# A change to a kernel

A Trainium2 kernel in raw Bass. Each change is traced through the code before it is run; then its result is given, and at the end why.

## The inputs

From the reference program:

~~~python
kernel_name = 'mk_audio_tower_d1_tok_aud1d1024_r4_db41bc'
~~~

The reference program's inputs, by name, type and shape:

~~~text
x: float32 [16, 2048]
L0_tok_W_h: float32 [32, 1024]
L0_tok_b_h: float32 [1024]
L0_tok_W_o: float32 [1024, 256]
L0_tok_b_o: float32 [256]
L0_tok_W_r: float32 [32, 256]
L0_tok_b_r: float32 [256]
L0_attn_ln_gamma: float32 [256]
L0_attn_ln_beta: float32 [256]
L0_attn_W_qkv: float32 [256, 768]
L0_attn_b_qkv: float32 [768]
L0_attn_W_proj: float32 [256, 256]
L0_attn_b_proj: float32 [256]
L0_ffn_clip_x: float32 [1]
L0_ffn_clip_down: float32 [1]
L0_ffn_w_gate: float32 [704, 256]
L0_ffn_w_up: float32 [704, 256]
L0_ffn_w_down: float32 [256, 704]
~~~

## The kernel

This version passes the check below. Parts that the changes do not touch are left out, as marked.

~~~python
from contextlib import ExitStack
import concourse.bass as bass
from concourse import mybir
F32 = mybir.dt.float32
F32R = mybir.dt.float32r
BF16 = mybir.dt.bfloat16
ALU = mybir.AluOpType
ACT = mybir.ActivationFunctionType
AX = mybir.AxisListType
P = 128
MAGIC = 12582912.0
QMAX = 127.0
EPS = 1e-5
TINY = 1.1754944e-38
TB = 2
GB = 4
LO_ON_VECTOR = (2, 5, 7)
def met(eng, sem):
    eng.wait_ge(sem, 1)
def ge(eng, sem, n):
    if not isinstance(n, int) or n > 0:
        eng.wait_ge(sem, n)
def audio_tower(nc, x, W_h, b_h, W_o, b_o, W_r, b_r, ln_gamma, ln_beta, W_qkv, b_qkv, W_proj, b_proj,
                clip_x, clip_down, w_gate, w_up, w_down, out):
    NB, L = x.shape
    NTOK, D = out.shape[1], out.shape[2]
    TL = L // NTOK
    DIN, MID = W_h.shape
    FF = w_gate.shape[0]
    DH = 16
    H = D // DH
    SCALE = float(DH) ** -0.5
    TG = NB // TB
    TT = TB * NTOK
    NG = NB // GB
    GT = GB * NTOK
    MC = MID // P
    KC = D // P
    FC = -(-FF // P)
    FL = FF - (FC - 1) * P
    FP = FC * P
    V1 = DH + 1
    WIN = 4 * DH
    BH = 64 // DH
    NCOL = MC + 2 * KC + 4
    assert NTOK == P and DIN == 32 and TL == 16 and D == 2 * P and H == 16 and GT == 512 and NB == 16
    with ExitStack() as ctx:
        top = nc.sbuf_base
        def sb(name, shape, dt=F32):
            return ctx.enter_context(nc.sbuf_tensor(name, shape, dt))
        def sem(name):
            return ctx.enter_context(nc.semaphore(name))
        bank = [ctx.enter_context(nc.psum_tensor(f"bank{i}", [P, 512], F32)) for i in range(8)]
# ... lines 54 to 79 left out
        xabs = sb("xabs", [P, NB])
        habs = sb("habs", [P, NG, FC])
        red = sb("red", [P, 2])
        g_max = sb("g_max", [1, 2])
# ... lines 84 to 86 left out
        def at(offset, name, shape, dt=F32):
            n = mybir.dt.size(dt)
            for s in shape[1:]:
                n *= s
            return nc.alloc_sbuf_tensor_at(name, shape, dt, offset=offset), offset + (n + 31) // 32 * 32
# ... lines 92 to 95 left out
        end_a = o
        hid_hi = [None, None]
        hid_lo = [None, None]
        pair_at = [end_a, None, None]
        for i in range(2):
            hid_hi[i], o = at(pair_at[i], f"hid_hi{i}", [P, MC, TT], F32R)
# ... lines 102 to 104 left out
        xm_all, o = at(o, "xm_all", [P, NB * NTOK], F32R)
        xm = [None, None]
        for i in range(2):
            xm[i], o = at(o, f"xm{i}", [P, TT], F32R)
# ... lines 109 to 114 left out
        gamma = cols[:, MC:MC + KC]
        beta = cols[:, MC + KC:MC + 2 * KC]
        bqk_raw = cols[:, MC + 2 * KC:NCOL]
        wo_hi, o = at(o, "wo_hi", [P, MC, D], F32R)
# ... lines 119 to 135 left out
        wo_raw, o = at(end_a - P * 64 - P * 48, "wo_raw", [P, MC, D])
        wq_raw, o = at(o, "wq_raw", [P, KC, 3 * D])
        assert o <= end_a
        qk = [None, None]
        k_hi = [None, None]
        qk_hi = [None, None]
        qk_lo = [None, None]
        km_hi = [None, None]
        km_lo = [None, None]
        for i in range(2):
            qk[i], o = at(pair_at[i], f"qk{i}", [P, 2 * KC, NTOK])
            k_hi[i], o = at(o, f"k_hi{i}", [P, KC, NTOK], F32R)
            qk_hi[i], o = at(o, f"qk_hi{i}", [P, KC, NTOK], F32R)
            qk_lo[i], o = at(o, f"qk_lo{i}", [P, 2 * KC, NTOK], F32R)
            km_hi[i], o = at(o, f"km_hi{i}", [P, KC, BH, NTOK], F32R)
            km_lo[i], o = at(o, f"km_lo{i}", [P, KC, BH, NTOK], F32R)
            assert o <= pair_at[i + 1]
        xn2, o = at(rest, "xn2", [P, NB, D])
        end_xn2 = o
        prob, o = at(o, "prob", [P, 4, BH, NTOK])
        prob_T, o = at(o, "prob_T", [P, 4, BH * NTOK])
        row_max, o = at(o, "row_max", [P, 4, BH])
        row_sum, o = at(o, "row_sum", [P, H])
        row_rcp, o = at(o, "row_rcp", [P, H])
        cx, o = at(o, "cx", [P, H, DH])
        cx_T, o = at(o, "cx_T", [P, KC, NTOK])
        assert o <= nc.sbuf_usable_end
        hT, o = at(base, "hT", [P, FC, NB * NTOK])
        assert o <= rest
        xi_f, o = at(end_xn2, "xi_f", [P, GB, D])
        xi_c, o = at(o, "xi_c", [P, GB, D], BF16)
        xi, o = at(o, "xi", [P, GB, D], BF16)
        xq_T, o = at(o, "xq_T", [P, KC, NB * NTOK], BF16)
        sg = [None] * 3
        for i in range(3):
            sg[i], o = at(o, f"sg{i}", [P, GT])
        up, y_at = at(o, "up", [P, GT])
        o = y_at
        hi_f = [None, None]
        for i in range(2):
            hi_f[i], o = at(o, f"hi_f{i}", [P, FC, TT])
        hi_c, o = at(o, "hi_c", [P, FC, TT], BF16)
        y, o = at(o, "y", [P, NB, D])
        assert o <= nc.sbuf_usable_end
        hq, o = at(end_xn2, "hq", [P, FC, NB * NTOK], BF16)
        assert o <= y_at
        assert o <= nc.sbuf_usable_end
        ld_x = sem("ld_x")
        ld_wh = sem("ld_wh")
        ld_wr = sem("ld_wr")
        ld_cols = sem("ld_cols")
        cols_ready = sem("cols_ready")
        cols_done = sem("cols_done")
        ld_wo = sem("ld_wo")
        ld_rows = sem("ld_rows")
        ld_wq = sem("ld_wq")
        ld_wp = sem("ld_wp")
        ld_ffn = sem("ld_ffn")
        ld_clip = sem("ld_clip")
        zeroed = sem("zeroed")
        consts = sem("consts")
        x_split = sem("x_split")
        xT_ready = sem("xT_ready")
        xm_all_done = sem("xm_all_done")
        w_split = sem("w_split")
        bias_ready = sem("bias_ready")
        bias_done = sem("bias_done")
        beta_done = sem("beta_done")
        orow_done = sem("orow_done")
        sig_done = sem("sig_done")
        table_done = sem("table_done")
        xm_done = sem("xm_done")
        hid_ready = sem("hid_ready")
        silu_done = sem("silu_done")
        hi_done = sem("hi_done")
        lo_vec = sem("lo_vec")
        lo_pool = sem("lo_pool")
        wo_done = sem("wo_done")
        h_done = sem("h_done")
# ... lines 215 to 266 left out
        hT_done = sem("hT_done")
        hT_pool = sem("hT_pool")
        habs_done = sem("habs_done")
        hi_f_done = sem("hi_f_done")
        hi_c_done = sem("hi_c_done")
# ... lines 272 to 276 left out
        def row(v):
            return v.rearrange("(a d) -> a d", a=1).broadcast_to([P, v.shape[0]])
        def flat(ap):
            return ap.rearrange("p a b -> p (a b)")
        HALF = MC // 2
        LO_POOL = [m for m in range(MC) if m not in LO_ON_VECTOR]
        PAIRS = FC
        assert PAIRS == TG - 2 and KC == 2
        ON_POOL = 1
        ON_VECTOR = [c for c in range(FC) if c % 3 != ON_POOL]
        UP_BANK = (4, 6, 7)
        assert FC == 6
        NV, NP_ = len(LO_ON_VECTOR), len(LO_POOL)
        block = ctx.enter_context(nc.Block())
        @block.sync
        def _(sp):
# ... lines 293 to 296 left out
            for i in range(4):
                sp.dma_start(wr_raw[DIN * i:DIN * (i + 1), :], W_r).then_inc(ld_wr, 16)
            sp.dma_start(wq_raw[:], W_qkv.rearrange("(k p) n -> p k n", p=P)).then_inc(ld_wq, 16)
            sp.dma_start(bv_raw[:], row(b_qkv[2 * D:3 * D])).then_inc(ld_wq, 16)
            sp.dma_start(bo_row[:], row(b_o)).then_inc(ld_rows, 16)
            sp.dma_start(br_row[:], row(b_r)).then_inc(ld_rows, 16)
# ... lines 303 to 313 left out
            def load(b, p):
                ge(sp, km_done, 2 * BH * (b - 1))
                sp.dma_start(qk[p][:], qk_all[:, :, bass.ds(b * NTOK, NTOK)]).then_inc(ld_att[p], 16)
            sp.wait_ge(qk_done, 4)
            sp.wait_ge(wo_done, NB - TB)
# ... lines 319 to 325 left out
            with sp.Fori(0, TG) as g:
                sp.wait_ge(y_done, TB * (g + 1))
                sp.dma_start(out[bass.ds(g * TB, TB), :, :].rearrange("b n d -> n b d"), y[:, bass.ds(g * TB, TB), :])\
                    .then_inc(st_out, 16)
            sp.wait_ge(st_out, 16 * TG)
        @block.scalar
        def _(act):
# ... lines 333 to 339 left out
            for i in range(NG):
                act.wait_ge(xT_ready, i + 1)
                act.activation(xm_all[:, i * GT:(i + 1) * GT], bank[2 + i][:], ACT.Copy).then_inc(xm_all_done, 1)
            act.wait_ge(cols_done, 1)
            def silus(g, ms):
                for m in ms:
                    act.wait_ge(hid_ready, MC * g + m + 1)
                    if m in LO_ON_VECTOR:
                        ge(act, lo_vec, NV * (g - 1) + LO_ON_VECTOR.index(m) + 1)
                    else:
                        ge(act, lo_pool, NP_ * (g - 1) + LO_POOL.index(m) + 1)
                    act.activation(hid[:, m, :], bank[m % 2][:, 0:TT], ACT.Silu, bias=bh[:, m:m + 1])\
                        .then_inc(silu_done, 1)
            def tokens(g, p):
                ge(act, wo_done, TB * (g - 1))
                act.activation(xm[p][:], xm_all[:, bass.ds(g * TT, TT)], ACT.Copy).then_inc(xm_done, 1)
            def xT_out(g):
                act.wait_ge(xnT_ready, g + 1)
                act.activation(flat(xT_hi[:]), bank[4][:], ACT.Copy).then_inc(xTh_done, 1)
            def qk_out(g, js=range(4)):
                for j in js:
                    act.wait_ge(qkv_ready, 5 * g + j + 1)
                    act.activation(qk_all[:, j, bass.ds(g * TT, TT)], bank[5 + j % 2][:, 0:TT], ACT.Identity,
                                   bias=bqk[:, j:j + 1]).then_inc(qk_done, 1)
            def step(g, p, first=False):
                silus(g + 1, range(HALF))
                tokens(g + 1, 1 - p)
                if not first:
                    xT_out(g - 1)
                silus(g + 1, range(HALF, MC))
                if not first:
                    qk_out(g - 1)
            silus(0, range(MC))
            tokens(0, 0)
            step(0, 0, first=True)
            act.wait_ge(bias_done, 2)
            with act.Fori(1, TG - 2, 2) as g:
# ... lines 377 to 380 left out
            def w_out(i):
                act.wait_ge(wT_ready, i + 1)
                n = 1024 if i != 4 else 512
                dst = flat_g[:, 1024 * i:1024 * i + n] if i < 3 else flat_d[:, 1024 * (i - 3):1024 * (i - 3) + n]
                act.activation(dst, bank[i % 2][:].bitcast(BF16)[:, 0:n], ACT.Copy).then_inc(wT_done, 1)
# ... lines 386 to 394 left out
            def exps(b, u):
                t = 4 * b + u
                act.wait_ge(sub_done, t + 1)
                act.activation(prob[:, u, :, :], prob[:, u, :, :], ACT.Exp, scale=SCALE).then_inc(exp_done, 1)
            def prob_out(b, u):
                t = 4 * b + u
                act.wait_ge(pT_ready, t + 1)
                ge(act, pv_done, t - 3)
                act.activation(prob_T[:, u, :], bank[4 + u % 2][:], ACT.Copy).then_inc(pT_done, 1)
            def cx_out(b):
                act.wait_ge(cxT_ready, b + 1)
                ge(act, proj_done, b)
                act.activation(flat(cx_T[:]), bank[7][:, 0:D], ACT.Copy).then_inc(cxT_done, 1)
            def attend(b, first=False, last=False):
                prob_out(b, 0)
                prob_out(b, 1)
                if not first:
                    cx_out(b - 1)
                    exps(b, 2)
                    exps(b, 3)
                prob_out(b, 2)
                if not last:
                    exps(b + 1, 0)
                prob_out(b, 3)
                if not last:
                    exps(b + 1, 1)
            act.activation(table_use[:, 1:2], ones[:, 0:1], ACT.Exp).then_inc(table_done, 1)
            for u in range(4):
                exps(0, u)
                qk_out(TG - 1, (u,))
            attend(0, first=True)
            attend(1)
            with act.Fori(2, NB - 2, 2) as b:
                attend(b)
                attend(b + 1)
            attend(NB - 2)
            attend(NB - 1, last=True)
            cx_out(NB - 1)
            act.wait_ge(ld_clip, 32)
            act.activation(clip_sig[:], clips[:], ACT.Exp, scale=-1.0).then_inc(sig_done, 1)
            act.activation(table_use[:, 2:3], ones[:, 0:1], ACT.Silu).then_inc(table_done, 1)
            def x_round(g):
                ge(act, xi_c_done, g)
                act.activation(flat(xi_f[:]), xn2[:, bass.ds(g * GB, GB), :].rearrange("p a b -> p (a b)"),
                               ACT.Copy, bias=MAGIC, scale=qsc[:, 0, 1:2]).then_inc(xi_f_done, 1)
            def x_out(g):
                act.wait_ge(xiT_ready, g + 1)
                act.activation(xq_T[:, :, bass.ds(g * GT, GT)],
                               bank[0][:].bitcast(BF16).rearrange("p (k n) -> p k n", k=KC), ACT.Copy).then_inc(xq_done, 1)
            def gates(g, ahead=True):
                for c in range(FC):
                    if ahead and c == 2:
                        x_round(g + 1)
                    if ahead and c == 5:
                        x_out(g + 1)
                    slot = c % 3
                    act.wait_ge(gate_ready, FC * g + c + 1)
                    if slot == ON_POOL:
                        ge(act, hT_pool, 2 * g + c // 3)
                    else:
                        ge(act, hT_done, 4 * g + ON_VECTOR.index(c) - 1)
                    act.activation(sg[slot][:], bank[1 + slot][:], ACT.Silu, scale=gu_scale[:, 0, c:c + 1])\
                        .then_inc(sg_done, 1)
                    if slot == ON_POOL:
                        act.wait_ge(up_ready, FC * g + c + 1)
                        act.activation(up[:], bank[UP_BANK[slot]][:], ACT.Copy, scale=gu_scale[:, 1, c:c + 1])\
                            .then_inc(up_done, 1)
            act.wait_ge(g_step, 4)
            x_round(0)
            x_out(0)
            act.wait_ge(scale_done, 1)
            gates(0)
            with act.Fori(1, NG - 1) as g:
                gates(g)
            gates(NG - 1, ahead=False)
            act.wait_ge(g_step, 8)
            def h_round(g, p):
                ge(act, hi_c_done, g - 1)
                act.activation(hi_f[p][:], hT[:, :, bass.ds(g * TT, TT)], ACT.Copy, bias=MAGIC, scale=qsc[:, 1, 1:2])\
                    .then_inc(hi_f_done, 1)
            h_round(0, 0)
            h_round(1, 1)
            with act.Fori(1, TG // 2) as i:
                h_round(2 * i, 0)
                h_round(2 * i + 1, 1)
        @block.gpsimd
        def _(pool):
            pool.memset(ident[:], 0.0).then_inc(consts, 1)
            pool.memset(ones[:], 1.0).then_inc(consts, 1)
            pool.memset(minus_half[:], -0.5).then_inc(consts, 1)
            for s in range(4):
# ... lines 486 to 492 left out
            pool.tensor_copy(ident_bf[:], ident[:]).then_inc(consts, 1)
            pool.wait_ge(ld_wq, 32)
            pool.wait_ge(cols_done, 1)
            for k in range(KC):
                pool.tensor_scalar(beta_wide[:, k, :], ones[:], beta[:, k:k + 1], 1.0, ALU.mult, ALU.mult)\
                    .then_inc(beta_done, 1)
            pool.wait_ge(ld_rows, 32)
            pool.tensor_tensor(bo_row[:], bo_row[:], br_row[:], ALU.add).then_inc(orow_done, 1)
            def lows(g, ms, p):
                for m in ms:
                    if m in LO_POOL:
                        pool.wait_ge(hi_done, MC * g + m + 1)
                        pool.tensor_tensor(hid_lo[p][:, m, :], hid[:, m, :], hid_hi[p][:, m, :].bitcast(F32),
                                           ALU.subtract).then_inc(lo_pool, 1)
            def token_root(g, b):
                pool.wait_ge(var_done, TB * g + b + 1)
                ge(pool, xn_done, TB * (g - 1) + b + 1)
                pool.tensor_tensor(rstd[:, b:b + 1], var2[:, b:b + 1], minus_half[:, 0:1], ALU.pow)\
                    .then_inc(rstd_done, 1)
            def step(g, p):
                lows(g + 1, range(HALF), 1 - p)
                token_root(g, 0)
                lows(g + 1, range(HALF, MC), 1 - p)
                token_root(g, 1)
            lows(0, range(MC), 0)
# ... lines 518 to 521 left out
            def row_parts(b, p, turn):
# ... lines 523 to 526 left out
                q, k = (qk[p][:, i:i + KC, :] for i in (0, KC))
                pool.tensor_scalar(qk_hi[p][:], q, 1.0, 1.0, ALU.mult, ALU.mult).then_inc(qk_hi_done, 1)
                pool.tensor_scalar(k_hi[p][:], k, 1.0, 1.0, ALU.mult, ALU.mult).then_inc(qk_hi_done, 1)
                pool.wait_ge(qk_hi_done, 2 * b + 2)
                pool.tensor_tensor(qk_lo[p][:, KC:2 * KC, :], k, k_hi[p][:].bitcast(F32), ALU.subtract)\
# ... lines 532 to 535 left out
                for m in range(BH):
                    for km, raw in ((km_hi, k_hi[p][:]), (km_lo, qk_lo[p][:, KC:2 * KC, :])):
                        pool.tensor_scalar(km[p][:, :, m, :], raw.bitcast(F32), head_mask[:, m:m + 1], 1.0,
                                           ALU.mult, ALU.mult).then_inc(km_done, 1)
            def root(b, p):
                pool.wait_ge(var2_done, b + 1)
                ge(pool, xn2_done, b - 1)
                pool.tensor_tensor(rstd[:, p:p + 1], var2[:, p:p + 1], minus_half[:, 0:1], ALU.pow)\
                    .then_inc(rstd2_done, 1)
# ... lines 545 to 563 left out
            def products(g):
                for c in range(ON_POOL, FC, 3):
                    met(pool, consts)
                    pool.wait_ge(sg_done, FC * g + c + 1)
                    pool.wait_ge(up_done, 2 * g + c // 3 + 1)
                    pool.tensor_tensor(hT[:, c, bass.ds(g * GT, GT)], up[:], sg[ON_POOL][:], ALU.mult)\
                        .then_inc(hT_pool, 1)
            with pool.Fori(0, NG) as g:
# ... lines 572 to 577 left out
        def _(dve):
# ... lines 579 to 585 left out
            for i, (ld, w, raw) in enumerate(((ld_wh, wh, wh_raw), (ld_wr, wr, wr_raw))):
# ... lines 587 to 590 left out
                if i == 0:
                    dve.wait_ge(cols_ready, 1)
                    dve.tensor_copy(cols[:], bank[6][:, 0:NCOL]).then_inc(cols_done, 1)
            dve.wait_ge(ld_wo, 16)
            dve.tensor_copy(wo_hi[:], wo_raw[:]).then_inc(w_split, 1)
            dve.wait_ge(w_split, 5)
            dve.tensor_tensor(wo_lo[:], wo_raw[:], wo_hi[:].bitcast(F32), ALU.subtract).then_inc(w_split, 1)
            def split(g, ms, p):
                for m in ms:
                    dve.wait_ge(silu_done, MC * g + m + 1)
                    ge(dve, wo_done, TB * (g - 1))
                    dve.tensor_copy(hid_hi[p][:, m, :], hid[:, m, :]).then_inc(hi_done, 1)
                    if m in LO_ON_VECTOR:
                        dve.wait_ge(hi_done, MC * g + m + 1)
                        dve.tensor_tensor(hid_lo[p][:, m, :], hid[:, m, :], hid_hi[p][:, m, :].bitcast(F32),
                                          ALU.subtract).then_inc(lo_vec, 1)
            def xT_rest(g):
                dve.wait_ge(xTh_done, g + 1)
                dve.tensor_tensor(flat(xT_lo[:]), bank[4][:], flat(xT_hi[:]).bitcast(F32), ALU.subtract)\
                    .then_inc(xTl_done, 1)
            def v_out(g):
                dve.wait_ge(qkv_ready, 5 * g + 5)
                dve.tensor_tensor(v_all[:, bass.ds(g * TB, TB), :, 0:DH],
                                  bank[7][:].rearrange("p (b h d) -> p b h d", b=TB, h=H),
                                  bv_row[:].rearrange("p (a h d) -> p a h d", a=1, h=H).broadcast_to([P, TB, H, DH]),
                                  ALU.add).then_inc(v_done, 1)
            def normalise(g, b):
                dve.wait_ge(rstd_done, TB * g + b + 1)
                ge(dve, xnT_ready, g)
                dve.tensor_scalar(xn[:, b, :], h[:, g * TB + b, :], mv[:, b, 0:1], rstd[:, b:b + 1],
                                  ALU.subtract, ALU.mult).then_inc(xn_done, 1)
            def stream(g, b):
                n = TB * g + b + 1
                dve.wait_ge(wo_done, n)
                ge(dve, xn_done, n - TB)
                dve.tensor_tensor(h[:, g * TB + b, :], bank[2 + b][:, 0:D], bo_row[:], ALU.add).then_inc(h_done, 1)
                met(dve, cols_done)
                dve.wait_ge(h_done, n)
                dve.bn_stats(stats[:], h[:, g * TB + b, :]).then_inc(st_done, 1)
                met(dve, cols_done)
                dve.wait_ge(st_done, n)
                dve.bn_aggr(mv[:, b, :], stats[:]).then_inc(mv_done, 1)
                dve.wait_ge(mv_done, n)
                dve.tensor_scalar(var2[:, b:b + 1], mv[:, b, 1:2], 1.0 + EPS, EPS * EPS, ALU.mult, ALU.add)\
                    .then_inc(var_done, 1)
            def quantise(raw, q, at, c, n):
                k = bass.ds(c + at, 2)
                raw, q = raw[:, bass.ds(c, 2), :], q[:, bass.ds(c, 2), :]
                dve.tensor_reduce(w_max[:, k], raw, AX.X, ALU.max, apply_absolute_value=True).then_inc(wq_step, 1)
                dve.wait_ge(wq_step, KC + 4 * n + 1)
                dve.tensor_scalar(w_scale[:, k], w_max[:, k], 1.0 / QMAX, TINY, ALU.mult, ALU.max).then_inc(wq_step, 1)
                dve.wait_ge(wq_step, KC + 4 * n + 2)
                dve.reciprocal(w_inv[:, k], w_scale[:, k]).then_inc(wq_step, 1)
                dve.wait_ge(wq_step, KC + 4 * n + 3)
                dve.tensor_tensor(raw, raw, w_inv[:, k].rearrange("p (c a) -> p c a", a=1)
                                  .broadcast_to([P, 2, raw.shape[2]]), ALU.mult).then_inc(wq_step, 1)
                dve.wait_ge(wq_step, KC + 4 * n + 4)
                dve.tensor_scalar(q, raw, MAGIC, MAGIC, ALU.add, ALU.subtract).then_inc(w_int, 1)
            def step(g, p):
                split(g + 1, range(HALF), 1 - p)
                stream(g, 0)
                xT_rest(g - 1)
                split(g + 1, range(HALF, MC), 1 - p)
                normalise(g, 0)
                stream(g, 1)
                normalise(g, 1)
                quantise(wg_raw, wg_q, 0, 2 * (g - 1), g - 1)
                v_out(g - 1)
            split(0, range(MC), 0)
            split(1, range(HALF), 1)
            dve.wait_ge(ld_wq, 32)
            dve.wait_ge(cols_done, 1)
            for k in range(KC):
                ins = dve.tensor_scalar(wq_hi[:, k, :], wq_raw[:, k, :], gamma[:, k:k + 1], None, ALU.mult)
                ins.then_inc(wq_step, 1)
            for k in range(KC):
                dve.wait_ge(wq_step, k + 1)
                ins = dve.scalar_tensor_tensor(wq_lo[:, k, :], wq_raw[:, k, :], gamma[:, k:k + 1],
                                               wq_hi[:, k, :].bitcast(F32), ALU.mult, ALU.subtract)
            ins.then_inc(w_split, 1)
            dve.wait_ge(bias_ready, 2)
            dve.tensor_tensor(bqk[:], bank[6][:, 0:4], bqk_raw[:], ALU.add).then_inc(bias_done, 1)
            dve.tensor_tensor(bv_row[:], bank[7][:, 0:D], bv_raw[:], ALU.add).then_inc(bias_done, 1)
            dve.wait_ge(consts, 8)
            for m in range(BH):
                dve.tensor_reduce(head_mask[:, m:m + 1],
                                  ident[:].rearrange("p (j m d) -> p m j d", m=BH, d=DH)[:, m, :, :],
                                  AX.XY, ALU.add).then_inc(bias_done, 1)
            dve.wait_ge(w_split, 7)
            dve.memset(v_all[:, :, :, DH:V1], 1.0).then_inc(v_done, 1)
            dve.memset(v_flat[:, NB * H * V1:], 0.0).then_inc(bias_done, 1)
            dve.wait_ge(bias_done, 3 + BH)
            dve.wait_ge(v_done, 1)
            dve.wait_ge(orow_done, 1)
            stream(0, 0)
            split(1, range(HALF, MC), 1)
            normalise(0, 0)
            stream(0, 1)
            normalise(0, 1)
            dve.wait_ge(ld_ffn, 80)
            dve.wait_ge(zeroed, 2)
            with dve.Fori(1, TG - 2, 2) as g:
                step(g, 1)
                step(g + 1, 0)
            quantise(wd_raw, wd_q, 2 * FC, 0, PAIRS)
            for k in range(KC):
                dve.tensor_scalar(wd_diag[:, k, :], ident[:], w_scale[:, 2 * FC + k:2 * FC + k + 1], None, ALU.mult)\
                    .then_inc(w_int, 1)
            stream(TG - 1, 0)
            xT_rest(TG - 2)
            normalise(TG - 1, 0)
            stream(TG - 1, 1)
            normalise(TG - 1, 1)
            v_out(TG - 2)
            xT_rest(TG - 1)
            def soften(b, u):
                t = 4 * b + u
                s = bank[u][:].rearrange("p (n k) -> p n k", n=BH)
                dve.wait_ge(scores_ready, 2 * b + u // 2 + 1)
                dve.tensor_reduce(row_max[:, u, :], s, AX.X, ALU.max).then_inc(max_done, 1)
                ge(dve, pT_ready, t - 3)
                dve.wait_ge(max_done, t + 1)
                dve.tensor_tensor(prob[:, u, :, :], s, row_max[:, u, :].rearrange("p (n a) -> p n a", a=1)
                                  .broadcast_to([P, BH, NTOK]), ALU.subtract).then_inc(sub_done, 1)
            def context(b):
                dve.wait_ge(pv_done, 4 * b + 4)
                c = bank[6][:, 0:H * V1].rearrange("p (h d) -> p h d", h=H)
                dve.tensor_scalar_max(row_sum[:].rearrange("p (h a) -> p h a", a=1), c[:, :, DH:V1], 1e-12)\
                    .then_inc(sum_done, 1)
                dve.wait_ge(sum_done, b + 1)
                dve.reciprocal(row_rcp[:], row_sum[:]).then_inc(rcp_done, 1)
                dve.wait_ge(rcp_done, b + 1)
                ge(dve, cxT_ready, b)
                dve.tensor_tensor(cx[:], c[:, :, 0:DH], row_rcp[:].rearrange("p (h a) -> p h a", a=1)
                                  .broadcast_to([P, H, DH]), ALU.mult).then_inc(cx_done, 1)
            def stream2(b, p):
                dve.wait_ge(proj_done, b + 1)
                dve.wait_ge(hb_done, b + 1)
                dve.tensor_tensor(h[:, b, :], bank[7][:, D:2 * D], h[:, b, :], ALU.add).then_inc(h2_done, 1)
                met(dve, cols_done)
                dve.wait_ge(h2_done, b + 1)
                dve.bn_stats(stats[:], h[:, b, :]).then_inc(st2_done, 1)
                met(dve, cols_done)
                dve.wait_ge(st2_done, b + 1)
                dve.bn_aggr(mv[:, p, :], stats[:]).then_inc(mv2_done, 1)
                dve.wait_ge(mv2_done, b + 1)
                dve.tensor_scalar(var2[:, p:p + 1], mv[:, p, 1:2], EPS, None, ALU.add).then_inc(var2_done, 1)
            def normalise2(b, p):
                dve.wait_ge(rstd2_done, b + 1)
                dve.tensor_scalar(xn2[:, b, :], h[:, b, :], mv[:, p, 0:1], rstd[:, p:p + 1],
                                  ALU.subtract, ALU.mult).then_inc(xn2_done, 1)
                dve.wait_ge(xn2_done, b + 1)
                dve.tensor_reduce(xabs[:, bass.ds(b, 1)], xn2[:, b, :], AX.X, ALU.max, apply_absolute_value=True)\
                    .then_inc(xabs_done, 1)
            def attend(b, p, first=False, second=False, last=False):
                if not first:
                    context(b - 1)
                    soften(b, 2)
                    soften(b, 3)
                if not first and not second:
                    normalise2(b - 2, p)
                if not last:
                    soften(b + 1, 0)
                    soften(b + 1, 1)
                if not first:
                    stream2(b - 1, 1 - p)
            for u in range(4):
                soften(0, u)
            v_out(TG - 1)
            attend(0, 0, first=True)
            attend(1, 1, second=True)
            with dve.Fori(2, NB - 2, 2) as b:
                attend(b, 0)
                attend(b + 1, 1)
            attend(NB - 2, 0)
            attend(NB - 1, 1, last=True)
            context(NB - 1)
            normalise2(NB - 2, 0)
            stream2(NB - 1, 1)
            normalise2(NB - 1, 1)
            def whole_scale(w, source):
                n = 4 * w
                dve.tensor_reduce(red[:, w:w + 1], source, AX.X, ALU.max).then_inc(g_step, 1)
                dve.wait_ge(g_pe, 2 * w + 1)
                dve.tensor_reduce(g_max[:, w:w + 1], bank[5][0:1, 0:P], AX.X, ALU.max).then_inc(g_step, 1)
                dve.wait_ge(g_pe, 2 * w + 2)
                dve.tensor_scalar(qsc[:, w, 0:1], bank[5][:, 0:1], clip_sig[:, w:w + 1], 1.0 / QMAX,
                                  ALU.mult, ALU.mult).then_inc(g_step, 1)
                dve.wait_ge(g_step, n + 3)
                dve.reciprocal(qsc[:, w, 1:2], qsc[:, w, 0:1]).then_inc(g_step, 1)
            dve.wait_ge(sig_done, 1)
            dve.tensor_scalar(clip_sig[:], clip_sig[:], 1.0, None, ALU.add).then_inc(sig_done, 1)
            dve.wait_ge(sig_done, 2)
            dve.reciprocal(clip_sig[:], clip_sig[:]).then_inc(sig_done, 1)
            dve.wait_ge(sig_done, 3)
            dve.wait_ge(xabs_done, NB)
            whole_scale(0, xabs[:])
            dve.tensor_scalar(gu_scale[:].rearrange("p t c -> p (t c)"), w_scale[:, 0:2 * FC], qsc[:, 0, 0:1], None,
                              ALU.mult).then_inc(scale_done, 1)
            def x_quantise(g):
                dve.wait_ge(xi_f_done, g + 1)
                dve.tensor_scalar(xi_c[:], xi_f[:], MAGIC, -QMAX - 1.0, ALU.subtract, ALU.max).then_inc(xi_c_done, 1)
                dve.wait_ge(xi_c_done, g + 1)
                ge(dve, xiT_ready, g)
                dve.tensor_scalar(xi[:], xi_c[:], QMAX, None, ALU.min).then_inc(xi_done, 1)
            def product(g, c):
                n = 4 * g + ON_VECTOR.index(c)
                dve.wait_ge(sg_done, FC * g + c + 1)
                dve.wait_ge(up_ready, FC * g + c + 1)
                dve.scalar_tensor_tensor(hT[:, c, bass.ds(g * GT, GT)], bank[UP_BANK[c % 3]][:],
                                         gu_scale[:, 1, c:c + 1], sg[c % 3][:], ALU.mult, ALU.mult).then_inc(hT_done, 1)
            def largest(g, c):
                if c % 3 == ON_POOL:
                    dve.wait_ge(hT_pool, 2 * g + c // 3 + 1)
                else:
                    dve.wait_ge(hT_done, 4 * g + ON_VECTOR.index(c) + 1)
                dve.tensor_reduce(habs[:, g, c:c + 1], hT[:, c, bass.ds(g * GT, GT)], AX.X, ALU.max,
                                  apply_absolute_value=True).then_inc(habs_done, 1)
            def gated(g, ahead=True):
                product(g, 0)
                product(g, 2)
                largest(g, 0)
                if ahead:
                    x_quantise(g + 1)
                product(g, 3)
                largest(g, 1)
                largest(g, 2)
                product(g, 5)
                largest(g, 3)
                largest(g, 4)
                largest(g, 5)
            dve.wait_ge(scale_done, 1)
            x_quantise(0)
            gated(0)
            with dve.Fori(1, NG - 1) as g:
                gated(g)
            gated(NG - 1, ahead=False)
            dve.wait_ge(habs_done, NG * FC)
            whole_scale(1, habs[:].rearrange("p g c -> p (g c)"))
            dve.wait_ge(wT_done, 6)
            dve.tensor_scalar(out_scale[:], down_scale[:], qsc[:, 1, 0:1], None, ALU.mult).then_inc(scale_done, 1)
            dve.wait_ge(scale_done, 2)
            def h_round(g, p):
                dve.wait_ge(hi_f_done, g + 1)
                ge(dve, hq_done, g)
                dve.tensor_scalar(hi_c[:], hi_f[p][:], MAGIC, -QMAX - 1.0, ALU.subtract, ALU.max).then_inc(hi_c_done, 1)
            def h_clip(g):
                dve.wait_ge(hi_c_done, g + 1)
                dve.tensor_scalar(hq[:, :, bass.ds(g * TT, TT)], hi_c[:], QMAX, None, ALU.min).then_inc(hq_done, 1)
            def scale_out(g, p):
                for b in range(TB):
                    dve.wait_ge(down_ready, TB * g + b + 1)
                    dve.tensor_tensor(y[:, g * TB + b, :], bank[2 * p + b][:, 0:D], out_scale[:], ALU.mult).then_inc(y_mul, 1)
            def out_pair(i, last=False):
                for p in range(2):
                    if not last:
                        h_round(2 * i + 2 + p, p)
                        h_clip(2 * i + 2 + p)
                    scale_out(2 * i + p, p)
            for p in range(2):
                h_round(p, p)
                h_clip(p)
            out_pair(0)
            with dve.Fori(1, TG // 2 - 1) as i:
                out_pair(i)
            out_pair(TG // 2 - 1, last=True)
        @block.tensor
        def _(pe):
# ... lines 859 to 867 left out
            def hidden(g, m):
                ge(pe, silu_done, MC * g + m - 1)
                pe.matmul(bank[m % 2][:, 0:TT], wh[:, m * P:(m + 1) * P], xm_all[:, bass.ds(g * TT, TT)],
                          start=True, stop=True).then_inc(hid_ready, 1)
            def token_out(g, b, p, ahead=True):
                o, tok = bank[2 + b][:, 0:D], slice(b * P, (b + 1) * P)
                if b == 0:
                    pe.wait_ge(xm_done, g + 1)
                ge(pe, h_done, TB * (g - 1) + b + 1)
                pe.matmul(o, xm[p][:, tok], wr[:], start=True, stop=False)
                for m in range(MC):
                    if b == 0:
                        pe.wait_ge(hi_done, MC * g + m + 1)
                    pe.matmul(o, hid_hi[p][:, m, tok], wo_hi[:, m, :], start=False, stop=False)
                    pe.matmul(o, hid_hi[p][:, m, tok], wo_lo[:, m, :], start=False, stop=False)
                    if ahead and m in (1, 4, 7):
                        hidden(g + 1, HALF * b + m // 3)
                for m in range(MC):
                    if b == 0 and m in LO_ON_VECTOR:
                        pe.wait_ge(lo_vec, NV * g + LO_ON_VECTOR.index(m) + 1)
                    elif b == 0:
                        pe.wait_ge(lo_pool, NP_ * g + LO_POOL.index(m) + 1)
                    ins = pe.matmul(o, hid_lo[p][:, m, tok], wo_hi[:, m, :], start=False, stop=(m == MC - 1))
                    if m == MC - 1:
                        ins.then_inc(wo_done, 1)
                    if ahead and m == 5:
                        hidden(g + 1, HALF * b + 3)
            def turn_stream(g):
                pe.wait_ge(xn_done, TB * (g + 1))
                for k in range(KC):
                    for b in range(TB):
                        i = k * TB + b
                        ins = pe.transpose(bank[4][:, i * P:(i + 1) * P], xn[:, b, k * P:(k + 1) * P], ident[:])
                ins.then_inc(xnT_ready, 1)
            def qkv(g):
                pe.wait_ge(xTh_done, g + 1)
                for j in range(4):
                    if j >= 2:
                        pe.wait_ge(qk_done, 4 * g + j - 1)
                    cols = slice(j * P, (j + 1) * P)
                    o = bank[5 + j % 2][:, 0:TT]
                    for k in range(KC):
                        pe.matmul(o, wq_hi[:, k, cols], xT_hi[:, k, :], start=(k == 0), stop=False)
                        pe.matmul(o, wq_lo[:, k, cols], xT_hi[:, k, :], start=False, stop=False)
                    if j == 0:
                        pe.wait_ge(xTl_done, g + 1)
                    for k in range(KC):
                        ins = pe.matmul(o, wq_hi[:, k, cols], xT_lo[:, k, :], start=False, stop=(k == KC - 1))
                    ins.then_inc(qkv_ready, 1)
                pe.wait_ge(v_done, g + 1)
                for b in range(TB):
                    o, tok = bank[7][:, b * D:(b + 1) * D], slice(b * P, (b + 1) * P)
                    n = 0
                    for k in range(KC):
                        for xa, wa in ((xT_hi, wq_hi), (xT_hi, wq_lo), (xT_lo, wq_hi)):
                            ins = pe.matmul(o, xa[:, k, tok], wa[:, k, 2 * D:3 * D], start=(n == 0), stop=(n == 5))
                            n += 1
                ins.then_inc(qkv_ready, 1)
                pe.wait_ge(qk_done, 4 * g + 4)
            def step(g, p):
                token_out(g, 0, p)
                turn_stream(g - 1)
                token_out(g, 1, p)
                qkv(g - 1)
            pe.wait_ge(w_split, 2)
            pe.wait_ge(xm_all_done, 1)
            for m in range(MC):
                hidden(0, m)
                if m == HALF:
                    pe.wait_ge(cols_done, 1)
                    pe.wait_ge(ld_wq, 32)
                if m >= HALF:
                    j = m - HALF
                    for k in range(KC):
                        ins = pe.matmul(bank[6][:, j:j + 1], wq_raw[:, k, j * P:(j + 1) * P], beta[:, k:k + 1],
                                        start=(k == 0), stop=(k == KC - 1))
            ins.then_inc(bias_ready, 1)
            pe.wait_ge(beta_done, KC)
            for k in range(KC):
                ins = pe.matmul(bank[7][:, 0:D], beta_wide[:, k, :], wq_raw[:, k, 2 * D:3 * D],
                                start=(k == 0), stop=(k == KC - 1))
            ins.then_inc(bias_ready, 1)
            pe.wait_ge(xm_all_done, NG)
            pe.wait_ge(w_split, 6)
            token_out(0, 0, 0)
            token_out(0, 1, 0)
            pe.wait_ge(bias_done, 2)
            pe.wait_ge(w_split, 7)
            with pe.Fori(1, TG - 2, 2) as g:
                step(g, 1)
                step(g + 1, 0)
            def turn_weights(i):
                o = bank[i % 2][:].bitcast(BF16)
                if i >= 2:
                    pe.wait_ge(wT_done, i - 1)
                if i < 3:
                    for s in range(8):
                        k, c = divmod(8 * i + s, 2 * FC)
                        ins = pe.transpose(o[:, s * P:(s + 1) * P], wg_q[:, c, k * P:(k + 1) * P], ident_bf[:])
                else:
                    for s in range(min(8, FC * KC - 8 * (i - 3))):
                        c, k = divmod(8 * (i - 3) + s, KC)
                        ins = pe.transpose(o[:, s * P:(s + 1) * P], wd_q[:, k, c * P:(c + 1) * P], ident_bf[:])
                ins.then_inc(wT_ready, 1)
            token_out(TG - 1, 0, 1, ahead=False)
            pe.wait_ge(consts, 9)
            pe.wait_ge(w_int, PAIRS)
            turn_weights(0)
            turn_weights(1)
            turn_stream(TG - 2)
            turn_weights(2)
            token_out(TG - 1, 1, 1, ahead=False)
            pe.wait_ge(w_int, PAIRS + 1)
            turn_weights(3)
# ... lines 982 to 984 left out
            for k in range(KC):
                ins = pe.matmul(bank[1][:, k * P:(k + 1) * P], ones[:], wd_diag[:, k, :], start=True, stop=True)
            ins.then_inc(wT_ready, 1)
            def scores(b, p, c):
                ge(pe, sub_done, 4 * b + 2 * c - 2)
                if c == 0 or isinstance(b, int):
                    pe.wait_ge(km_done, 2 * BH * (b + 1))
                for i, (q, k) in enumerate(((qk_hi[p][:, c], km_hi[p]), (qk_hi[p][:, c], km_lo[p]),
                                            (qk_lo[p][:, c], km_hi[p]))):
                    for r in range(2):
                        rows = slice(64 * r, 64 * (r + 1))
                        ins = pe.matmul(bank[2 * c + r][:], q[rows, :],
                                        k[rows, c, :, :].rearrange("p m t -> p (m t)"), start=(i == 0), stop=(i == 2))
                ins.then_inc(scores_ready, 1)
            def turn(b, u):
                t = 4 * b + u
                pe.wait_ge(exp_done, t + 1)
                ge(pe, pT_done, t - 1)
                for n in range(BH):
                    ins = pe.transpose(bank[4 + u % 2][:, n * P:(n + 1) * P], prob[:, u, n, :], ident[:])
                ins.then_inc(pT_ready, 1)
            def weigh(b, u):
                if u == 0:
                    ge(pe, cx_done, b)
                pe.wait_ge(pT_done, 4 * b + u + 1)
                for n in range(BH):
                    head = BH * u + n
                    ins = pe.matmul(bank[6][:, head * V1:head * V1 + WIN], prob_T[:, u, n * P:(n + 1) * P],
                                    v_flat[:, bass.ds(b * H * V1 + head * V1, WIN)], start=True, stop=True)
                ins.then_inc(pv_done, 1)
            def turn_context(b):
                pe.wait_ge(cx_done, b + 1)
                ge(pe, h2_done, b)
                for k in range(KC):
                    ins = pe.transpose(bank[7][:, k * P:(k + 1) * P],
                                       cx[:].rearrange("p h d -> p (h d)")[:, k * P:(k + 1) * P], ident[:])
                ins.then_inc(cxT_ready, 1)
            def project(b):
                pe.wait_ge(cxT_done, b + 1)
                for k in range(KC):
                    ins = pe.matmul(bank[7][:, D:2 * D], cx_T[:, k, :], wp[:, k, :], start=(k == 0), stop=(k == KC - 1))
                ins.then_inc(proj_done, 1)
# ... lines 1027 to 1043 left out
            qkv(TG - 2)
            turn_stream(TG - 1)
            pe.wait_ge(wT_done, 6)
            scores(0, 0, 0)
            scores(0, 0, 1)
            qkv(TG - 1)
            pe.wait_ge(ld_wp, 32)
            attend(0, 0, first=True)
            pe.wait_ge(v_done, TG + 1)
            attend(1, 1)
            with pe.Fori(2, NB - 2, 2) as b:
                attend(b, 0)
                attend(b + 1, 1)
            attend(NB - 2, 0)
            attend(NB - 1, 1, last=True)
            weigh(NB - 1, 3)
            turn_context(NB - 1)
            project(NB - 1)
            def whole_scale(w):
                n = 4 * w
                pe.wait_ge(g_step, n + 1)
                pe.matmul(bank[5][0:1, 0:P], red[:, w:w + 1], ident[:], start=True, stop=True).then_inc(g_pe, 1)
                pe.wait_ge(g_step, n + 2)
                pe.matmul(bank[5][:, 0:1], ones[0:1, :], g_max[:, w:w + 1], start=True, stop=True).then_inc(g_pe, 1)
            whole_scale(0)
            def turn_x(g):
                pe.wait_ge(xi_done, g + 1)
                ge(pe, xq_done, g)
                for k in range(KC):
                    for b in range(GB):
                        i = k * GB + b
                        ins = pe.transpose(bank[0][:].bitcast(BF16)[:, i * P:(i + 1) * P], xi[:, b, k * P:(k + 1) * P],
                                           ident_bf[:])
                ins.then_inc(xiT_ready, 1)
            def gate_up(g, ahead=True):
                pe.wait_ge(xq_done, g + 1)
                for c in range(FC):
                    if ahead and c == 5:
                        turn_x(g + 1)
                    slot = c % 3
                    for t, (o, ready) in enumerate(((bank[1 + slot], gate_ready), (bank[UP_BANK[slot]], up_ready))):
                        if t == 0:
                            ge(pe, sg_done, FC * g + c - 2)
                        elif slot == ON_POOL:
                            ge(pe, up_done, 2 * g + c // 3)
                        else:
                            ge(pe, hT_done, 4 * g + ON_VECTOR.index(c) - 1)
                        for k in range(KC):
                            ins = pe.matmul(o[:], wg_T[:, k, t, c * P:(c + 1) * P], xq_T[:, k, bass.ds(g * GT, GT)],
                                            start=(k == 0), stop=(k == KC - 1))
                        ins.then_inc(ready, 1)
            turn_x(0)
            gate_up(0)
            with pe.Fori(1, NG - 1) as g:
                gate_up(g)
            gate_up(NG - 1, ahead=False)
            whole_scale(1)
            def down(g, p):
                pe.wait_ge(hq_done, g + 1)
                for b in range(TB):
                    ge(pe, y_mul, TB * (g - 2) + b + 1)
                    for c in range(FC):
                        ins = pe.matmul(bank[2 * p + b][:, 0:D], hq[:, c, bass.ds(g * TT + b * P, P)], wd_T[:, c, :],
                                        start=(c == 0), stop=(c == FC - 1))
                    ins.then_inc(down_ready, 1)
            down(0, 0)
            down(1, 1)
            with pe.Fori(1, TG // 2) as i:
                down(2 * i, 0)
                down(2 * i + 1, 1)
_INS = ["x", "L0_tok_W_h", "L0_tok_b_h", "L0_tok_W_o", "L0_tok_b_o", "L0_tok_W_r", "L0_tok_b_r", "L0_attn_ln_gamma",
        "L0_attn_ln_beta", "L0_attn_W_qkv", "L0_attn_b_qkv", "L0_attn_W_proj", "L0_attn_b_proj", "L0_ffn_clip_x",
        "L0_ffn_clip_down", "L0_ffn_w_gate", "L0_ffn_w_up", "L0_ffn_w_down"]
def kernel(**inputs):
    import numpy as np
# ... lines 1119 to 1123 left out
    for name in _INS:
        a = np.ascontiguousarray(inputs[name])
        arrays[f"in_{name}"] = a
        args.append(nc.dram_tensor(f"in_{name}", a.shape, _mybir.dt.from_np(a.dtype), kind="ExternalInput").ap())
    rows, length = inputs["x"].shape
    out = nc.dram_tensor("out_h", (rows, length // 16, inputs["L0_tok_b_o"].shape[0]), _mybir.dt.float32,
# ... lines 1130 to 1134 left out
~~~

## The check

Each version is built for the chip and then run in the instruction-level simulator with its race detector on. The run must end, and the outputs must be finite and agree with the reference within bounds. A version can fail by a data race, a semaphore race, a deadlock, NaN or inf, wrong values, a read of memory that it has not written, or a refusal by the build. The simulator fills memory that was never written with NaN and refuses most reads of bytes that still belong to an earlier tile.

## Change 1, to the kernel above

~~~diff
--- before.py
+++ after.py
@@ -174,6 +174,7 @@
         hi_f = [None, None]
         for i in range(2):
             hi_f[i], o = at(o, f"hi_f{i}", [P, FC, TT])
+        magnitude, o = at(o, "magnitude", [P, GT])
         hi_c, o = at(o, "hi_c", [P, FC, TT], BF16)
         y, o = at(o, "y", [P, NB, D])
         assert o <= nc.sbuf_usable_end
@@ -443,9 +444,9 @@
                                bank[0][:].bitcast(BF16).rearrange("p (k n) -> p k n", k=KC), ACT.Copy).then_inc(xq_done, 1)
             def gates(g, ahead=True):
                 for c in range(FC):
-                    if ahead and c == 2:
+                    if ahead and c == 0:
                         x_round(g + 1)
-                    if ahead and c == 5:
+                    if ahead and c == 4:
                         x_out(g + 1)
                     slot = c % 3
                     act.wait_ge(gate_ready, FC * g + c + 1)
@@ -804,14 +805,14 @@
                     dve.wait_ge(hT_pool, 2 * g + c // 3 + 1)
                 else:
                     dve.wait_ge(hT_done, 4 * g + ON_VECTOR.index(c) + 1)
-                dve.tensor_reduce(habs[:, g, c:c + 1], hT[:, c, bass.ds(g * GT, GT)], AX.X, ALU.max,
-                                  apply_absolute_value=True).then_inc(habs_done, 1)
+                dve.tensor_scalar(magnitude[:], hT[:, c, bass.ds(g * GT, GT)], -1.0, None, ALU.mult, ALU.max,
+                                  accum_out=habs[:, g, c:c + 1]).then_inc(habs_done, 1)
             def gated(g, ahead=True):
                 product(g, 0)
+                if ahead:
+                    x_quantise(g + 1)
                 product(g, 2)
                 largest(g, 0)
-                if ahead:
-                    x_quantise(g + 1)
                 product(g, 3)
                 largest(g, 1)
                 largest(g, 2)
@@ -933,14 +934,12 @@
             pe.wait_ge(xm_all_done, 1)
             for m in range(MC):
                 hidden(0, m)
-                if m == HALF:
-                    pe.wait_ge(cols_done, 1)
-                    pe.wait_ge(ld_wq, 32)
-                if m >= HALF:
-                    j = m - HALF
-                    for k in range(KC):
-                        ins = pe.matmul(bank[6][:, j:j + 1], wq_raw[:, k, j * P:(j + 1) * P], beta[:, k:k + 1],
-                                        start=(k == 0), stop=(k == KC - 1))
+            pe.wait_ge(cols_done, 1)
+            pe.wait_ge(ld_wq, 32)
+            for j in range(4):
+                for k in range(KC):
+                    ins = pe.matmul(bank[6][:, j:j + 1], wq_raw[:, k, j * P:(j + 1) * P], beta[:, k:k + 1],
+                                    start=(k == 0), stop=(k == KC - 1))
             ins.then_inc(bias_ready, 1)
             pe.wait_ge(beta_done, KC)
             for k in range(KC):
@@ -1078,7 +1077,7 @@
             def gate_up(g, ahead=True):
                 pe.wait_ge(xq_done, g + 1)
                 for c in range(FC):
-                    if ahead and c == 5:
+                    if ahead and c == 4:
                         turn_x(g + 1)
                     slot = c % 3
                     for t, (o, ready) in enumerate(((bank[1 + slot], gate_ready), (bank[UP_BANK[slot]], up_ready))):
~~~

### Trace

1. Hunks in order.
 - SBUF map: new `magnitude` [P, 512] F32, 2048 bytes, after `hi_f`; `hi_c` and `y` move up.
 - ACT `gates`: `x_round(g+1)` moves from c == 2 to c == 0, `x_out(g+1)` from c == 5 to c == 4 (xi_f, xq_T, bank 0; xi_f_done, xq_done).
 - DVE `largest`: `tensor_reduce` with absolute value becomes `tensor_scalar` by -1.0 with `ALU.max` and `accum_out` into habs; it writes `magnitude`.
 - DVE `gated`: `x_quantise(g+1)` moves to just after `product(g, 0)`.
 - PE prologue: bias matmuls into bank 6 leave the hidden loop and follow it.
 - PE `gate_up`: `turn_x(g+1)` moves from c == 5 to c == 4.

2. Space. From end_xn2: xi_f 4096, xi_c 2048, xi 2048, xq_T 8192, sg 6144, up 2048, so y_at is at 24576. Two hi_f of 6144 bring 36864; `magnitude` takes 36864 to 38912; hi_c 3072 and y 16384 end at 58368. The growth is 2048 bytes. `rest` is set on left-out lines, so the total cannot be formed; `hq` is bounded by the unchanged y_at.

3. Does `magnitude` alias anything live in the gate phase? The FFN names in its chain lie apart, and the attention scratch ends at 18624 from end_xn2, below it. hT ends at or before `rest`. Early raw buffers have left-out offsets, so an alias with them is not settled here. Nothing reads `magnitude`, so its bytes need no earlier writer.

4. Can the earlier x pipeline deadlock? Take g = 0. ACT x_round(1) waits xi_c_done >= 1, supplied by DVE `x_quantise(0)` before `gated(0)`. It raises xi_f_done to 2 before gate 0's Silu. DVE product(0,0) waits sg_done 1 and up_ready 1, both from chunk 0. x_quantise(1) then waits xi_f_done 2 and xiT_ready 1, both supplied. It raises xi_done to 2. PE at c == 4 runs turn_x(1), waiting xi_done 2 and xq_done 1, before its chunk-4 matmuls. ACT at c == 4 calls x_out(1), waiting xiT_ready 2, before waiting for gate_ready 5. No cycle. At g = 1 and 2 all counts rise by one trip; g = 3 has ahead=False in all three engines, and PE still waits xq_done 4, given during g = 2.

5. Is anything overwritten too early? x_round(g+1) rewrites xi_f after xi_c_done g+1, the completion of its last reader. x_quantise(g+1) rewrites xi_c; the previous `min` that reads xi_c has raised xi_done, which PE waited for before xiT_ready, and `ge(dve, xiT_ready, g)` stands with g+1, but only after the xi_c write. Before that write, product(g,0) waited sg_done, which follows the gate matmul, xq_done g+1, xiT_ready and xi_done g+1. That chain orders the reader. Bank 0 is protected by `ge(pe, xq_done, g)`.

6. Do the moved products stall a slot? product(g,2) now follows x_quantise. ACT chunk 3 needs hT_done 4g + 1; product(g,0) supplies it. ACT chunk 5 needs hT_done 4g + 2, from product 2, which comes after x_quantise but depends on nothing from chunk 4 or 5. PE chunk 3's up matmul likewise needs only 4g + 1. These close.

7. PE prologue. hidden(0, m) for m = 2..7 waits silu_done 1..6; ACT gets past `act.wait_ge(cols_done, 1)` from DVE, which needs no bias matmul. After the loop, `cols_done` and `ld_wq` are still waited for before bank 6 is overwritten and beta is read. The four columns j = 0..3 have the same operands, and the last `ins` raises bias_ready. `dve.wait_ge(bias_ready, 2)` still has its two increments. Closed.

8. Is the new `largest` ordered? It reads hT after the same hT_done or hT_pool waits and raises habs_done once, so 24 arrivals still meet `NG * FC`. It also writes `magnitude` each time. largest(g,1) and largest(g,2) are adjacent with no wait on habs_done between them. This is a write after a write on VectorE with no reader. The Trainium skill's VectorE page says that the next op does not start until the pipe empties, and that this is no data-visibility fence for a read. With no read of `magnitude`, the stored bytes are harmless; whether the detector objects to the pair remains a possible fault.

9. What does habs now hold? The old line took max|h| through `apply_absolute_value=True`. The new one has op0 mult by -1.0, no second scalar, and max for the accumulator: `magnitude` holds -h and habs holds max(-h), that is, the negated minimum. No operand brings back h itself, so a positive element never raises the result. For a chunk with values -2 and +5 the old value is 5 and the new one 2 (at least).

10. Does a later line restore the absolute value? `whole_scale(1, habs...)` reduces with plain max, PE transposes `red`, and plain max runs again. The result is the largest negative magnitude over the whole tensor. It scales `qsc[:, 1, :]`, `out_scale` and the rounding in `h_round`. hT is silu(gate) times up, and up takes either sign, so positive extremes are as likely as negative ones. When the largest magnitude is positive, the step shrinks, positive tails clip at QMAX and every int8 rounding shifts, finite but unlike the reference. When it happens to be negative, the scale comes out right.

11. Is the operand form legal? Input, output and accumulator are all fp32 SBUF on VectorE; the skill describes tensor_scalar with an accumulator output. Nothing printed refuses it.

12. Weighing: the reordered pipeline and the bias matmuls close. The loss of the absolute value is definite in meaning, with its visible effect depending on the sign of the extreme element; the `magnitude` rewrite is a lesser possible race. The forecast is finite wrong outputs through a wrong scale of the down projection.

Verdict before the run: it gives wrong values (chance of passing: 22 in 100).

### Result

The version failed with a data race.

~~~text
RaceCondition: Single-core race (core 0)
WRITE(magnitude_113) without proper synchronization with prior op WRITE(magnitude_113) which is DVE instruction #530, but this WRITE is only synchronized with DVE instructions through #527.
Prior Instruction I-2143 : DVE TensorScalarPtr wait:S[hT_done]>=1 out=[dt.float32@magnitude_113_set:[[512, 128], [1, 512]], dt.float32@habs_set:[[24, 128], [1, 1]]] in=[dt.float32@hT_102_set:[[12288, 128], [1, 512]], -1] op0=AluOpType.mult reverse0=False op1=AluOpType.max reverse1=False apply_transpose=False is_tensor_scalar_addr=False is_scalar_tensor_tensor=False is_tensor_tensor_scan=False negate_second_output=False  update:S[habs_done]++1
Current Instruction I-2148 : DVE TensorScalarPtr wait:S[hT_pool]>=1 out=[dt.float32@magnitude_113_set:[[512, 128], [1, 512]], dt.float32@habs_set+1:[[24, 128], [1, 1]]] in=[dt.float32@hT_102_set+2048:[[12288, 128], [1, 512]], -1] op0=AluOpType.mult reverse0=False op1=AluOpType.max reverse1=False apply_transpose=False is_tensor_scalar_addr=False is_scalar_tensor_tensor=False is_tensor_tensor_scan=False negate_second_output=False  update:S[habs_done]++1
~~~

## Trying a fix

Step 8 found it: I-2143 (DVE #530, `habs`) and I-2148 (`habs+1`, synchronised through #527) are `largest(0, 0)` and `largest(0, 1)`, both writing `magnitude`. A wait would leave step 9's loss of the absolute value. Restoring the reduction at that line mends both and drops the shared scratch.

~~~diff
--- before.py
+++ after.py
@@ -175,5 +175,4 @@
         for i in range(2):
             hi_f[i], o = at(o, f"hi_f{i}", [P, FC, TT])
-        magnitude, o = at(o, "magnitude", [P, GT])
         hi_c, o = at(o, "hi_c", [P, FC, TT], BF16)
         y, o = at(o, "y", [P, NB, D])
@@ -806,6 +805,6 @@
                 else:
                     dve.wait_ge(hT_done, 4 * g + ON_VECTOR.index(c) + 1)
-                dve.tensor_scalar(magnitude[:], hT[:, c, bass.ds(g * GT, GT)], -1.0, None, ALU.mult, ALU.max,
-                                  accum_out=habs[:, g, c:c + 1]).then_inc(habs_done, 1)
+                dve.tensor_reduce(habs[:, g, c:c + 1], hT[:, c, bass.ds(g * GT, GT)], AX.X, ALU.max,
+                                  apply_absolute_value=True).then_inc(habs_done, 1)
             def gated(g, ahead=True):
                 product(g, 0)
~~~

Each `largest` now writes only its own `habs` column, so no shared destination remains, and the true absolute maximum sets the down scale. The 24 arrivals on `habs_done` stay, and the space falls by 2048 bytes. The earlier x rounds, transposes and later bias matmuls are kept. The remaining risk is a race in that reordered pipeline in later trips, which the first message may have hidden; its wait chains appear closed. Chance of passing: 93 in 100.

The patched version passed the check.

The run confirms that the race is gone and that the moved x rounds, transposes and bias matmuls pass together; the patched version was not run on a chip. The patch cures the fault by removing the shared destination, and gives up the accumulator form of `largest`. That form's wrong values were read from code, never compared in a run. A wait on `habs_done` before each rewrite of `magnitude` would order the writes, but no run tested it.

## Why change 1 failed

The rule comes from the message: writes by two VectorE instructions to the same bytes need a semaphore path or an explicit drain from the first to the second. The only printed wait on `habs_done` is `dve.wait_ge(habs_done, NG * FC)`, after the group loop, and the message puts the other waits before `largest(0, 1)` at DVE #527, so nothing ordered its `magnitude` write after that of `largest(0, 0)`, #530. Before the change each `largest` wrote its own column of `habs`.

On a chip this overlap would do no harm: no printed line reads `magnitude`, so its final bytes do not matter.

The trace in hindsight. Step 8 reached the right buffer and the missing wait but left it open whether the detector would object. It called the stored bytes harmless because nothing reads them, and cited the VectorE page's statement that the next op starts after the pipe empties, although that page also says an op that is not held starts earlier. The message shows that the checker does not accept queue order as an order between these two VectorE writes.

Step 8 named the adjacent `largest(g,1)` and `largest(g,2)`. An earlier pair is already unordered: `largest(g, 0)` and `largest(g, 1)`, around `product(g, 3)`. Following `habs_done` to its sole printed wait, after the loop, would have shown it.

Step 12 put the value fault above a race met first, in the first group. Steps 9 and 10 read the code plausibly: -1.0 with `ALU.max` has no absolute value. The failing run stopped at the race without comparing values, so it neither confirms nor refutes them. The patched version restores `apply_absolute_value=True`, so it lacks that doubt.

To carry over. When a VectorE instruction gains a scratch output reused on every call, check that each call waits on a semaphore that follows the previous write, or comes after an explicit drain, even though one engine makes both writes and even when nothing reads the scratch; the checker in this case reports the unordered pair.
